# A change to a kernel

A Trainium2 kernel in raw Bass. Each change is traced through the code before it is run; then its result is given, and at the end why.

## The inputs

From the reference program:

~~~python
kernel_name = 'mk_hybrid_d1_jaxref_r4_53d7ef'
~~~

The reference program's inputs, by name, type and shape:

~~~text
L0_attn_a_X: float32 [2, 2048, 256]
L0_attn_a_ln1_w: float32 [2, 256]
L0_attn_a_ln1_b: float32 [2, 256]
L0_attn_a_ln2_w: float32 [2, 256]
L0_attn_a_ln2_b: float32 [2, 256]
L0_attn_a_WQ: float32 [2, 8, 256, 32]
L0_attn_a_WK: float32 [2, 8, 256, 32]
L0_attn_a_WV: float32 [2, 8, 256, 32]
L0_attn_a_gn_w: float32 [2, 256]
L0_attn_a_gn_b: float32 [2, 256]
L0_attn_a_WG: float32 [2, 256, 256]
L0_attn_a_WO: float32 [2, 256, 256]
L0_attn_a_ffn_w1: float32 [2, 256, 1024]
L0_attn_a_ffn_b1: float32 [2, 1024]
L0_attn_a_ffn_w2: float32 [2, 1024, 256]
L0_attn_a_ffn_b2: float32 [2, 256]
L0_attn_b_Wq: float32 [256, 256]
L0_attn_b_Wk: float32 [64, 256]
L0_attn_b_Wv: float32 [64, 256]
L0_attn_b_Wo: float32 [256, 256]
L0_attn_b_q_gain: float32 [16]
L0_attn_b_pair_mix: float32 [8, 2, 2]
L0_ffn_w_up: float32 [1024, 256]
L0_ffn_w_down: float32 [256, 1024]
~~~

## The kernel

This version passes the check below. Parts that the changes do not touch are left out, as marked.

~~~python
from contextlib import ExitStack
import numpy as np
import concourse.bass as bass
from concourse import mybir
F32 = mybir.dt.float32
F32R = mybir.dt.float32r
BF16 = mybir.dt.bfloat16
ALU = mybir.AluOpType
ACT = mybir.ActivationFunctionType
AX = mybir.AxisListType
P = 128
D = 256
KD = D // P
FF = 1024
MF = FF // P
B, S = 2, 2048
L = 2
T = B * S
NT = T // P
TB = 4
NB = NT // TB
BT = TB * P
EPS = 1e-5
def at_least(eng, sem, value):
    if isinstance(value, int) and value <= 0:
        return
    eng.wait_ge(sem, value)
def apart(eng, waited):
    eng.sem_inc(waited, 1)
# ... lines 30 to 39 left out
def live(idx, total):
    return not isinstance(idx, int) or 0 <= idx < total
def high_half(nc, job):
    src, hi, _ = job
    return nc.scalar.activation(hi, src, ACT.Copy)
def low_half(nc, job):
    src, hi, lo = job
    return nc.vector.tensor_tensor(lo, src, hi.bitcast(F32), ALU.subtract)
# ... lines 48 to 51 left out
def final_block(b):
    return isinstance(b, int) and b == NB - 1
# ... lines 54 to 57 left out
def ffn(nc, name, X, ident, lane, *, up, down, norm=None, hidden_bias=None, out_bias=None,
# ... lines 59 to 62 left out
    with ExitStack() as c:
        def sb(n, shape, dt=F32):
            return c.enter_context(nc.sbuf_tensor(f"{name}_{n}", shape, dt))
        def sem(n):
            return nc.alloc_semaphore(f"{name}_{n}")
        def bank(n):
            return c.enter_context(nc.psum_tensor(f"{name}_{n}", [P, BT], F32))
# ... lines 70 to 72 left out
        xn, xt, xt_hi, xt_lo, mv, scale = lane
# ... lines 74 to 76 left out
        if ternary:
# ... lines 78 to 82 left out
            rms = sb("rms", [P, 2, TB])
            inv_rms = sb("inv_rms", [P, 2, TB])
            sqp = bank("sqp")
            tp = [bank("tp0")] * KD
        else:
            tp = [bank(f"tp{k}") for k in range(KD)]
# ... lines 89 to 103 left out
        pool_waited, dve_waited = sem("pool_waited"), sem("dve_waited")
        prefetched = sem("prefetched")
        hi_done = sem("hi_done")
        v_cleared = sem("v_cleared")
        v_summed, v_centred = sem("v_summed"), sem("v_centred")
# ... lines 109 to 114 stand in the diff
        work_done = sem("work_done")
        scale_done = sem("scale_done")
# ... lines 117 to 120 left out
        xt_ready = sem("xt_ready")
# ... lines 122 to 125 left out
        pool_sq = sem("pool_sq")
        act_sq = sem("act_sq")
        sq_added = sem("sq_added")
# ... lines 129 to 133 left out
        rms_work = sem("rms_work")
# ... lines 135 to 146 left out
        KNOWN = 2 if ready else 0
        at_first, at_second = (3, 5) if ternary else (1, 4)
        POOL_SQUARES, ACT_SQUARES = (3, 5), (0, 1, 2, 4, 6, 7)
        POOL_SQ, ACT_SQ = len(POOL_SQUARES), len(ACT_SQUARES)
        def squares_until(pieces, m):
# ... lines 152 to 157 stand in the diff
            return X[:, bass.ds(TB * (b - NB) + t if last_block(b) or after_last(b) else TB * b + t, n), :]
        def fresh(b):
            return live(b, TOTAL) and not (ready and at_start(b))
        def unmeasured(b):
            return live(b, MEASURED) and not (isinstance(b, int) and b < KNOWN)
# ... lines 163 to 204 left out
        def _(pool):
# ... lines 206 to 212 left out
            if ready:
                pool.sem_inc(work_done, KNOWN * (5 if ternary else 1))
                pool.sem_inc(scale_done, KNOWN)
            if window is not None:
                nc.gpsimd.memset(window["minus_half"][:, :], -0.5)
                nc.gpsimd.memset(window["padded"][:, :, :, :, :], 0.0)
                nc.gpsimd.memset(window["kt"][:, :, :, :], 0.0)
                nc.gpsimd.memset(window["v_odd"][:, :, :, WD:SEG], 1.0)
                nc.gpsimd.memset(window["v_even"][:, :, :, :], 0.0).then_inc(v_cleared, 1)
                pool.wait_ge(v_cleared, 1)
                nc.gpsimd.memset(window["v_even"][:, :, :, WD:SEG], 1.0)
            def window_gain():
                gain = window["gain"]
# ... lines 226 to 232 stand in the diff
                if ternary or next_norm == "ternary" and (last_block(b) or after_last(b)):
                    squared_scales(b, k)
# ... lines 235 to 238 left out
                apart(pool, pool_waited)
                nc.gpsimd.tensor_scalar(work[:, 0, :], mv[:, k, :, 1], EPS, None, ALU.add).then_inc(work_done, 1)
# ... lines 241 to 243 left out
            def squared_scales(b, k):
# ... lines 245 to 247 left out
                apart(pool, pool_waited)
                nc.gpsimd.tensor_scalar(work[:, 0, :], var, EPS, None, ALU.add).then_inc(work_done, 1)
                nc.gpsimd.tensor_tensor(work[:, 1, :], var, powers[:, 1, :], ALU.pow).then_inc(work_done, 1)
# ... lines 251 to 256 left out
                apart(pool, pool_waited)
                nc.gpsimd.tensor_scalar(work[:, 0, :], work[:, 2, :], 1e-8, None, ALU.mult).then_inc(work_done, 1)
# ... lines 259 to 281 left out
            def add_squares(b, m):
                if m in (2, 4):
                    pool.wait_ge(pool_sq, POOL_SQ * b + squares_until(POOL_SQUARES, m + 1))
                pool.wait_ge(act_sq, ACT_SQ * b + squares_until(ACT_SQUARES, m + 1))
                nc.gpsimd.tensor_tensor(h_sq[:, m, :], h_sq[:, m, :], h_sq[:, m + 1, :], ALU.add).then_inc(sq_added, 1)
# ... lines 287 to 293 left out
            def add_constants(b, i, k):
# ... lines 295 to 301 left out
                apart(pool, pool_waited)
                nc.gpsimd.tensor_tensor(blk, blk, out_bias[:, :].unsqueeze(1).to_broadcast([P, TB, D]),
                                        ALU.add).then_inc(added, 1)
            def body(i):
                for k in range(2):
# ... lines 307 to 316 left out
                    if live(b, NB):
                        add_squares(b, 0)
                        pool_square(b, 3)
                        add_squares(b, 2)
                    if unmeasured(g):
                        if window is not None and last_block(g):
                            plain_scale(g, k)
                        else:
                            squared_scales(g, k)
                    if live(b - 1, NB):
# ... lines 327 to 333 stand in the diff
        @block.vector
        def _(dve):
            def statistics(b, t):
                if t == 0:
                    at_least(dve, mv_done, b)
                    if window is not None and last_block(b):
                        dve.wait_ge(y_done, YD * (NB // 2 + 1))
                nc.vector.bn_stats(stats[:, t, :], rows(b, t).rearrange("p o d -> p (o d)")).then_inc(stats_done, 1)
            def aggregate(b, k):
# ... lines 343 to 345 left out
                apart(dve, dve_waited)
# ... lines 347 to 411 left out
            def ternary_piece(k):
                j, cols = k // 8, slice(BT * (k // 2 % 4), BT * (k // 2 % 4 + 1))
                src, out = make_ternary[j]
# ... lines 415 to 420 left out
                nc.vector.scalar_tensor_tensor(out=out[:, cols], in0=src[:, cols], scalar=limit[:, 0, j:j + 1],
                                               in1=below[:, :], op0=ALU.is_gt, op1=ALU.subtract).then_inc(made, 1)
            def mix_weights(step):
                wo, mix, out_hi, out_lo = window["wo"], window["mix"], window["out_hi"], window["out_lo"]
                for a in range(2):
# ... lines 426 to 430 left out
                    if step == 1:
                        dve.wait_ge(mix_first, a + 1)
                        nc.vector.scalar_tensor_tensor(out=mixed[:, 1, a, :], in0=wo[:, 1, :],
                                                       scalar=mix[:, 1, a:a + 1], in1=mixed[:, 0, a, :],
                                                       op0=ALU.mult, op1=ALU.add).then_inc(mix_whole, 1)
                    if step == 2:
                        dve.wait_ge(mix_whole, a + 1)
                        nc.vector.tensor_copy(out_hi[:, a, :], mixed[:, 1, a, :]).then_inc(mix_high, 1)
                    if step == 3:
# ... lines 440 to 451 stand in the diff
                                            ).then_inc(w_added, 1)
# ... lines 453 to 456 left out
                if g == 2 and window is not None and m >= 4:
                    mix_weights(m - 4)
                if g == 3 and window is not None and m == 5:
# ... lines 460 to 464 left out
            def body(i):
                for k in range(2):
                    g = 2 * i + k
                    b = g - 2
                    for m in range(MF):
                        if m == 0 and not ternary and fresh(g - 1):
# ... lines 471 to 475 left out
                        if m == 0 and ternary and fresh(g - 1):
# ... lines 477 to 483 stand in the diff
                            statistics(g, 2 * m - 1)
# ... lines 485 to 492 left out
            if ready:
                dve.sem_inc(stats_done, KNOWN * TB)
                dve.sem_inc(mv_done, KNOWN)
                dve.sem_inc(xn_done, 1)
                dve.sem_inc(xt_ready, KD)
            skewed(dve, body, N, first=2, last=2)
        @block.scalar
        def _(act):
# ... lines 501 to 513 left out
            def act_square(b, m):
                act.wait_ge(h_read, MF * b + m + 1)
                at_least(act, sq_used if m < MF // 2 else sums_full, b)
                nc.scalar.activation(h_sq[:, m, :], h[:, m % R, :], ACT.Square).then_inc(act_sq, 1)
            def inputs(b, j, k):
                act.wait_ge(tp_full, KD * b + j + 1)
                at_least(act, h_full, MF * (b - 1))
                if ternary:
                    nc.scalar.activation(xt_hi[:, k, j, :], tp[j][:, :], ACT.Copy).then_inc(xt_read, 1)
# ... lines 523 to 525 left out
                for out in (xt[:, j, :], xt_hi[:, k, j, :]):
                    if last_block(b) and next_norm == "ternary":
                        last = nc.scalar.activation(out, tp[j][:, :], ACT.Copy)
                    else:
                        last = nc.scalar.activation(out, tp[j][:, :], ACT.Identity,
                                                    bias=ln[:, 1, j:j + 1], scale=ln[:, 0, j:j + 1])
                last.then_inc(xt_read, 1)
            def sums_out(b):
# ... lines 534 to 540 stand in the diff
                        act.wait_ge(v_centred, 1)
                if g == 3 and m < len(halves):
                    high_half(nc, halves[m]).then_inc(hi_done, 1)
                if g == 2 and m >= 4 and make_ternary:
# ... lines 545 to 549 left out
                    src = make_ternary[j][0][:, 2 * BT * half:2 * BT * (half + 1)]
                    nc.scalar.activation(h_dump[:, :], src, ACT.Abs, accum_out=w_sums[:, j, half:half + 1]
                                         ).then_inc(w_summed, 1)
            def body(i):
                for k in range(2):
                    g = 2 * i + k
                    b = g - 2
                    for m in range(MF):
                        if live(b, NB):
# ... lines 559 to 565 stand in the diff
                        if m == 4 and ternary and live(b - 1, NB):
                            sums_out(b - 1)
                        if isinstance(g, int):
                            for_next_stage(g, m)
            if ready:
                act.sem_inc(xt_read, KD)
# ... lines 572 to 575 left out
        def _(pe):
            up_passes = [(xt_hi, w) for w in up] + [(xt_lo, up[0])]
            down_passes = [(h_hi, w) for w in down] + [(h_lo, down[0])]
            def up_product(b, m, k):
                if m == 0:
                    pe.wait_ge(xt_ready, KD * (b + 1))
                at_least(pe, h_read, MF * b + m - 1)
                todo = [(j, x, w) for j in range(KD) for x, w in up_passes]
# ... lines 584 to 602 left out
            def transposes(b, j):
                pe.wait_ge(xn_done, b + 1)
                if ternary:
                    at_least(pe, xt_ready, KD * b + j)
                else:
                    at_least(pe, xt_read, KD * (b - 1) + j + 1)
                for t in range(TB):
                    last = nc.tensor.transpose(tp[j][:, t * P:(t + 1) * P], xn[:, t, j * P:(j + 1) * P], ident[:, :])
# ... lines 611 to 619 stand in the diff
                if half == 0:
                    at_least(pe, ms_done, b)
                for m in pieces:
                    for t in range(TB):
                        last = nc.tensor.matmul(sqp[SEG * t:SEG * (t + 1), 0:P], ones[:, :], h_sq[:, m, t * P:(t + 1) * P],
                                                start=(half == 0 and m == 0), stop=(half == 1 and m == pieces[-1]))
                last.then_inc(sums_full if half else sq_used, 1)
# ... lines 627 to 632 stand in the diff
                pe.wait_ge(xt_read, KD * 2 + 1)
                nc.tensor.matmul(tp[0][:, 0:2], all_ones[:, :], w_total[:, :], start=True, stop=True
# ... lines 635 to 637 left out
            if ready:
                pe.sem_inc(tp_full, KD)
            def body(i):
                for k in range(2):
                    g = 2 * i + k
                    b = g - 2
                    for m in range(MF):
                        if live(b, NB):
                            up_product(b, m, k)
                        if ternary and m == (1 if last_block(b) else 3) and live(b - 1, NB):
# ... lines 648 to 661 stand in the diff
                            weight_total()
            skewed(pe, body, N, first=2, last=2)
H, HD = 8, 32
# ... lines 665 to 667 left out
def retention_tables():
# ... lines 669 to 675 left out
        return np.repeat(m, 2, axis=-1)
# ... lines 677 to 679 left out
    rotary = np.stack([cos, sin], 1).reshape(S // P, P, 2, 2, HD).transpose(1, 0, 2, 3, 4)
# ... lines 681 to 692 left out
def retention(nc, name, X, ident, lane, *, qkv, gate, out_w, norm, gn, rotary, decay, group_eps, carry, state_decay,
              causal, loads=(), halves=(), next_norm=None, first=None):
    with ExitStack() as c:
        def sb(n, shape, dt=F32):
            return c.enter_context(nc.sbuf_tensor(f"{name}_{n}", shape, dt))
        def sem(n):
            return nc.alloc_semaphore(f"{name}_{n}")
# ... lines 700 to 706 left out
        minus_half = sb("minus_half", [P, 2 * H])
        xn, xt, xt_hi, xt_lo, mv, next_scale = lane
# ... lines 709 to 726 left out
        pj = [c.enter_context(nc.psum_tensor(f"{name}_pj{k}", [P, BT], F32)) for k in range(2)]
# ... lines 728 to 736 left out
        pool_waited, dve_waited = sem("pool_waited"), sem("dve_waited")
# ... lines 738 to 746 left out
        xt_ready = sem("xt_ready")
# ... lines 748 to 751 left out
        v_done = sem("v_done")
# ... lines 753 to 765 left out
        sq_done = sem("sq_done")
        sq_sum_done = sem("sq_sum_done")
# ... lines 768 to 777 left out
        U = 2 * TB
        N = NT // U
        NH = NT // 2
# ... lines 781 to 783 left out
        def rows(i, at, t, n=1):
# ... lines 785 to 787 left out
        def fresh(b):
            return live(b, TOTAL) and not (first is None and at_start(b))
# ... lines 790 to 1301 left out
WH, WKV, WD = 16, 4, 16
WIN = 64
NC = P // WIN
PAIRS = WH // WKV // 2
SEG = 32
MASKED = -1e30
def window_tables():
# ... lines 1309 to 1312 left out
    tab = np.stack([np.concatenate([cos, cos], 1), np.concatenate([sin, -sin], 1)], 1)
    tab = tab.reshape(S // P, P, 2, WD).transpose(1, 0, 2, 3)
    n = (np.arange(P) % WIN)[:, None]
    m = np.arange(WIN)[None, :]
    own, before = np.where(m <= n, 0.0, MASKED), np.where(m > n, 0.0, MASKED)
    none = np.full((P, WIN), MASKED)
    mask = np.zeros((P, 2, NC, PAIRS, P))
    for v, b in ((0, none), (1, before)):
        mask[:, v, 0] = np.concatenate([own, b], 1)[:, None, :]
# ... lines 1322 to 1328 stand in the diff
            return c.enter_context(nc.sbuf_tensor(f"{name}_{n}", shape, dt))
        def sem(n):
            return nc.alloc_semaphore(f"{name}_{n}")
        NH = WH + WKV
        QKV = (WH + 2 * WKV) * WD
# ... lines 1334 to 1338 left out
        next_xn, _, lane_hi, lane_lo, next_mv, next_scale = lane
        next_stats = sb("next_stats", [P, 2 * TB, 6])
# ... lines 1341 to 1351 stand in the diff
        pt = sb("probs_t", [P, WKV, NC * PAIRS, P])
        y_cols = sb("y_cols", [P, NC * PAIRS, P])
        inv = sb("inv", [P, 2, NC * PAIRS * WKV])
        yn = sb("yn", [P, NC, PAIRS * WKV * WD])
        yt_hi = sb("yt_hi", [P, 2, NC, WIN], F32R)
        yt_lo = sb("yt_lo", [P, 2, NC, WIN], F32R)
        sc = c.enter_context(nc.psum_tensor(f"{name}_sc", [P, WKV, BT], F32))
        wide = c.enter_context(nc.psum_tensor(f"{name}_wide", [P, BT], F32))
        tp = c.enter_context(nc.psum_tensor(f"{name}_tp", [P, BT], F32))
        pj = c.enter_context(nc.psum_tensor(f"{name}_pj", [P, BT], F32))
        tr = c.enter_context(nc.psum_tensor(f"{name}_tr", [P, BT], F32))
        pool_waited, dve_waited = sem("pool_waited"), sem("dve_waited")
# ... lines 1364 to 1373 left out
        xt_ready = sem("xt_ready")
        qkv_full = sem("qkv_full")
        raw_done = sem("raw_done")
        sq_done = sem("sq_done")
        sq_sum_done = sem("sq_sum_done")
        rms_work = sem("rms_work")
        rms_done = sem("rms_done")
        rot_done = sem("rot_done")
        rot_sum_done = sem("rot_sum_done")
        v_work = sem("v_work")
        v_done = sem("v_done")
        padded_done = sem("padded_done")
# ... lines 1386 to 1406 left out
        U = R
        N = NT // U
        C0 = 1
# ... lines 1410 to 1415 stand in the diff
            at = k - lag
            return bass.ds((U // 2) * i + at // 2 + (NT // 2) * (at % 2), 1)
        @block.gpsimd
        def _(pool):
            for k, e in enumerate((0.5, -1.0)):
                nc.gpsimd.memset(powers[:, k, :], e).then_inc(powers_set, 1)
# ... lines 1422 to 1427 stand in the diff
                apart(pool, pool_waited)
                nc.gpsimd.tensor_scalar(next_work[:, 0, :], var, EPS, None, ALU.add).then_inc(next_work_done, 1)
                nc.gpsimd.tensor_tensor(next_work[:, 1, :], var, powers[:, 0, :], ALU.pow).then_inc(next_work_done, 1)
                pool.wait_ge(next_work_done, 2)
                nc.gpsimd.tensor_tensor(next_work[:, 2, :], next_work[:, 0, :], powers[:, 0, :], ALU.pow
                                        ).then_inc(next_work_done, 1)
                pool.wait_ge(next_work_done, 3)
                apart(pool, pool_waited)
# ... lines 1436 to 1441 left out
                nc.gpsimd.tensor_tensor(next_scale.rearrange("p k t -> p (k t)"), next_work[:, 2, :], powers[:, 1, :],
                                        ALU.pow).then_inc(next_scale_done, 1)
            def norm_scale(n, k):
                pool.wait_ge(mv_done, n + 1)
                at_least(pool, xn_done, n - 1)
                apart(pool, pool_waited)
                nc.gpsimd.tensor_scalar(work[:, :], mv[:, k % 2, 1:2], EPS, None, ALU.add).then_inc(eps_added, 1)
# ... lines 1449 to 1451 left out
            def values(n, k):
# ... lines 1453 to 1455 left out
                v_cols = raw[:, k % 2, NH * WD:QKV].rearrange("p (g d) -> p g d", g=WKV)
                apart(pool, pool_waited)
                nc.gpsimd.tensor_copy(v_odd[:, r, :, 0:WD], v_cols).then_inc(v_work, 1)
                pool.wait_ge(v_work, 2 * n + 1)
                apart(pool, pool_waited)
                nc.gpsimd.tensor_copy(v_even[0:WIN, r, :, 0:WD], v_cols[0:WIN]).then_inc(v_work, 1)
                pool.wait_ge(v_work, 2 * n + 2)
                apart(pool, pool_waited)
                nc.gpsimd.tensor_copy(v_even[WIN:P, (r + 2) % R, :, 0:WD], v_cols[WIN:P]).then_inc(v_done, 1)
                pool.wait_ge(v_done, n + 1)
            def head_scales(n):
                pool.wait_ge(sq_sum_done, n + 1)
                apart(pool, pool_waited)
                nc.gpsimd.tensor_scalar(rms[:, 0, :], sq_sum[:, :], 1.0 / WD, 1e-6, ALU.mult, ALU.add
                                        ).then_inc(rms_work, 1)
                pool.wait_ge(rms_work, 2 * n + 1)
                nc.gpsimd.tensor_tensor(rms[:, 1, :], rms[:, 0, :], minus_half[:, :], ALU.pow
                                        ).then_inc(rms_work, 1)
                pool.wait_ge(rms_work, 2 * n + 2)
                at_least(pool, padded_done, n)
                nc.gpsimd.tensor_tensor(rms[:, 2, :], rms[:, 1, :], gain[:, :], ALU.mult).then_inc(rms_done, 1)
            def even_keys(n, k):
# ... lines 1478 to 1480 left out
                apart(pool, pool_waited)
                nc.gpsimd.tensor_copy(kt[:, r, 2, :], kt[:, r, 0, :])
                nc.gpsimd.tensor_copy(kt[:, (r + 2) % R, 3, :], kt[:, r, 1, :]).then_inc(kt_moved, 1)
# ... lines 1484 to 1494 stand in the diff
                    if isinstance(n, int) and n == NT + 2:
# ... lines 1496 to 1498 left out
        def _(dve):
            dve.sem_inc(yt_ready, C0)
# ... lines 1501 to 1506 stand in the diff
            def next_aggregate():
                flat = next_mv.rearrange("p k t c -> p (k t) c")
                dve.wait_ge(next_stats_done, 2 * TB)
                apart(dve, dve_waited)
# ... lines 1511 to 1522 left out
            def statistics(n, i, k):
# ... lines 1524 to 1527 left out
                apart(dve, dve_waited)
# ... lines 1529 to 1540 left out
            def rotate(n, i, k, lag):
# ... lines 1542 to 1544 left out
                src = raw[:, at % 2, 0:NH * WD].rearrange("p (h d) -> p h d", h=NH)
                tab = win_rotary[:, bass.ds((U // 2) * i + at // 2, 1), :, :].rearrange(
                    "p o f d -> p (o f) d")
                hd = WD // 2
# ... lines 1549 to 1555 left out
            def square_sums(n):
                dve.wait_ge(sq_done, n + 1)
                at_least(dve, rms_work, 2 * n)
                nc.vector.tensor_reduce(sq_sum[:, :], sq[:, :].rearrange("p (h d) -> p h d", h=NH),
                                        axis=AX.X, op=ALU.add).then_inc(sq_sum_done, 1)
# ... lines 1561 to 1571 left out
            def row_max(n, g):
# ... lines 1573 to 1575 left out
                nc.vector.tensor_reduce(minus_top[:, g, :], sc[:, g, :].rearrange("p (c m) -> p c m", m=P),
                                        axis=AX.X, op=ALU.max, negate=True).then_inc(top_done, 1)
            def divide(n, k):
                dve.wait_ge(back_full, n + 1)
                rows = wide[:, :].rearrange("p (c e) -> p c e", e=SEG)
                nc.vector.reciprocal(inv[:, k % 2, :], rows[:, :, WD]).then_inc(inv_done, 1)
                dve.wait_ge(inv_done, n + 1)
                at_least(dve, yt_full, C0 + n)
                nc.vector.tensor_tensor(yn[:, :, :].rearrange("p c (e d) -> p (c e) d", d=WD), rows[:, :, 0:WD],
                                        inv[:, k % 2, :].unsqueeze(2).to_broadcast([P, NC * PAIRS * WKV, WD]),
                                        ALU.mult).then_inc(yn_done, 1)
# ... lines 1587 to 1592 left out
            def residual(n, i, k, lag):
                dve.wait_ge(wo_full, C0 + n + 1)
                x_row = X[:, row(i, k, lag), :].rearrange("p o d -> p (o d)")
                nc.vector.tensor_tensor(x_row, pj[:, 0:D], x_row, ALU.add).then_inc(wo_done, 1)
            def body(i):
                for k in range(U):
                    n = U * i + k
                    if live(n - 6, NT):
# ... lines 1601 to 1607 stand in the diff
                    if live(n - 4, NT):
                        for g in range(WKV):
# ... lines 1610 to 1620 stand in the diff
                        next_input_low(1)
                    if live(n - 6, NT):
                        residual(n - 6, i, k, 6)
                    if fresh(n):
                        statistics(n, i, k)
                    if isinstance(n, int) and n == NT:
# ... lines 1627 to 1636 left out
        def _(act):
# ... lines 1638 to 1647 left out
            def raw_out(n, k):
                act.wait_ge(qkv_full, n + 1)
                at_least(act, rot_done, n - 1)
                at_least(act, v_done, n - 1)
                nc.scalar.activation(raw[:, k % 2, :], pj[:, 0:QKV], ACT.Copy).then_inc(raw_done, 1)
                at_least(act, sq_sum_done, n)
                nc.scalar.activation(sq[:, :], pj[:, 0:NH * WD], ACT.Square).then_inc(sq_done, 1)
# ... lines 1655 to 1679 left out
            def next_input_high(j):
                act.wait_ge(next_tp_full, j + 1)
                act.wait_ge(qkv_full, NT)
                nc.scalar.activation(lane_hi[:, 0, j, :], sc[:, j, :], ACT.Copy).then_inc(next_hi_done, 1)
            def body(i):
                for k in range(U):
# ... lines 1686 to 1695 left out
                        probs_out(n - 5, 3)
                    if live(n - 4, NT):
# ... lines 1698 to 1705 stand in the diff
                    if live(n - 5, NT):
                        columns_out(n - 5)
                    if live(n - 4, NT):
                        exponential(n - 4, 3)
                        probs_out(n - 4, 0)
                    if isinstance(n, int) and n == NT + 4:
# ... lines 1712 to 1717 stand in the diff
        def _(pe):
# ... lines 1719 to 1724 stand in the diff
                for t in range(TB):
                    last = nc.tensor.transpose(sc[:, j, t * P:(t + 1) * P], next_xn[:, t, j * P:(j + 1) * P], ident[:, :])
# ... lines 1727 to 1739 left out
            def three(out, x, w):
                todo = [(j, a, b) for j in range(KD) for a, b in ((0, 0), (0, 1), (1, 0))]
# ... lines 1742 to 1744 left out
            def project(n, k):
                pe.wait_ge(xt_ready, n + 1)
                if live(n - 5, NT):
                    pe.wait_ge(wo_done, C0 + n - 4)
                else:
                    at_least(pe, sq_done, n)
                xs = (lane_hi, lane_lo)
                three(pj[:, 0:QKV], lambda a, j: xs[a][:, 0, j, slot(k)], lambda b, j: qkv[b][:, j, :]
                      ).then_inc(qkv_full, 1)
# ... lines 1754 to 1839 left out
            def body(i):
                for k in range(U):
# ... lines 1842 to 1857 left out
                        transpose_probs(n - 5, 3)
                    if here:
# ... lines 1860 to 1867 stand in the diff
                    if past:
                        weighted(n - 5, k - 5)
# ... lines 1870 to 1883 left out
def hybrid_block(nc, d, out):
    x_blocks = d["x"].rearrange("(b q) d -> b q d", q=BT)
    out_blocks = out.rearrange("(b q) d -> b q d", q=BT)
    with ExitStack() as ctx:
        def sb(n, shape, dt=F32, at=ctx):
            return at.enter_context(nc.sbuf_tensor(n, shape, dt))
# ... lines 1890 to 1893 left out
        X = sb("X", [P, NT, D])
# ... lines 1895 to 1899 left out
        xt_hi = sb("xt_hi", [P, 2, KD, BT], F32R)
        xt_lo = sb("xt_lo", [P, 2, KD, BT], F32R)
# ... lines 1902 to 1916 left out
        win_stage, at = {}, 0
# ... lines 1918 to 1927 left out
        with ExitStack() as c:
            tabs = {n: sb(n, list(d[n].shape), at=c)
                    for n in ("rotary", "decay", "group_eps", "carry", "state_decay", "causal")}
            qkv = pair("qkv", [P, KD, 3 * D], c)
# ... lines 1932 to 1935 left out
            def pieces(stage, w, at):
# ... lines 1937 to 1945 left out
            early = [(whole(kept[n]), d[n]) for n in ("ident", "ln1")]
# ... lines 1947 to 1950 left out
            for layer in range(L):
                last = layer == L - 1
                with nc.cleanup_on_exit():
                    retention(nc, f"ret{layer}", X, ident, lane, qkv=qkv, gate=gate, out_w=out_w,
                              norm=kept["ln1"][:, layer], gn=kept["gn"][:, layer], loads=ffn_stages[layer],
                              halves=ffn_halves[layer], next_norm=kept["ln2"][:, layer],
                              first=None if layer else dict(x=d["x"], early=early, weights=ret_stages[0], tables=tables,
                                                            halves=ret_halves[0], values=values[0]), **tabs)
                with nc.cleanup_on_exit():
                    ffn(nc, f"ffn{layer}", X, ident, lane, up=up, down=down, norm=kept["ln2"][:, layer],
# ... lines 1961 to 1963 left out
                        halves=() if last else ret_halves[layer + 1], values=None if last else values[layer + 1],
                        make_ternary=make_ternary if last else (),
                        next_norm="ternary" if last else kept["ln1"][:, layer + 1])
        win_qkv = pair("win_qkv", [P, KD, (WH + 2 * WKV) * WD], ctx)
        win_out = pair("win_out", [P, 2, D], ctx)
        gain_at = sum(int(np.prod(win_stage[n][1].shape[1:])) for n in ("win_wqkv", "win_wo", "pair_mix"))
        gain = staging[:, gain_at:gain_at + WH + WKV]
        NH = WH + WKV
# ... lines 1972 to 1983 stand in the diff
                             win_rotary=win_stage["win_rotary"][0], **for_window)
        with nc.cleanup_on_exit():
            ffn(nc, "ternary_ffn1", X, ident, lane, up=(up_t,), down=(down_t,), out_dram=out_blocks)
# ... lines 1987 to 2027 left out
~~~

## The check

Each version is built for the chip and then run in the instruction-level simulator with its race detector on. The run must end, and the outputs must be finite and agree with the reference within bounds. A version can fail by a data race, a semaphore race, a deadlock, NaN or inf, wrong values, a read of memory that it has not written, or a refusal by the build. The simulator fills memory that was never written with NaN and refuses most reads of bytes that still belong to an earlier tile.

## Change 1, to the kernel above

~~~diff
--- before.py
+++ after.py
@@ -109,6 +109,10 @@
         w_summed, w_added, total_done = sem("w_summed"), sem("w_added"), sem("total_done")
         limit_done, below_done, made = sem("limit_done"), sem("below_done"), sem("made")
         mix_first, mix_whole, mix_high, ones_set = sem("mix_first"), sem("mix_whole"), sem("mix_high"), sem("ones_set")
+        lo_done, gain_set = sem("lo_done"), sem("gain_set")
+        qkv_full, raw_done, sq_done, values_done = sem("qkv_full"), sem("raw_done"), sem("sq_done"), sem("values_done")
+        sq_sum_done, head_work, head_scaled = sem("sq_sum_done"), sem("head_work"), sem("head_scaled")
+        rot_done, rot_sum_done = sem("rot_done"), sem("rot_sum_done")
         powers_set = sem("powers_set")
         stats_done = sem("stats_done")
         mv_done = sem("mv_done")
@@ -152,6 +156,10 @@
             return sum(p <= m for p in pieces)
         pieces_at = {at: k for k, at in enumerate([(3, m) for m in (5, 6, 7)] + [(NB, m) for m in (1, 2, 4, 5, 6, 7)] +
                                                   [(NB + 1, m) for m in range(1, 8)])}
+        def second(g):
+            return 4 if window is not None and isinstance(g, int) and g == NB + 1 else at_second
+        def adds_late(b):
+            return window is not None and final_block(b)
         def rows(b, t=0, n=1):
             if window is not None and last_block(b):
                 return X[:, bass.ds(t // 2 + NT // 2 * (t % 2), n), :]
@@ -226,7 +234,31 @@
                 pool.wait_ge(prefetched, 16 * len(loads))
                 nc.gpsimd.memset(gain[:, WH:WH + WKV], 1.0)
                 apart(pool, pool_waited)
-                nc.gpsimd.tensor_scalar(gain[:, 0:WH], gain[:, 0:WH], WD ** -0.5, None, ALU.mult)
+                nc.gpsimd.tensor_scalar(gain[:, 0:WH], gain[:, 0:WH], WD ** -0.5, None, ALU.mult).then_inc(gain_set, 1)
+            def first_head_scales():
+                rms = window["rms"]
+                pool.wait_ge(gain_set, 1)
+                pool.wait_ge(sq_sum_done, 1)
+                apart(pool, pool_waited)
+                nc.gpsimd.tensor_scalar(rms[:, 0, :], window["sq_sum"][:, :], 1.0 / WD, 1e-6, ALU.mult, ALU.add
+                                        ).then_inc(head_work, 1)
+                pool.wait_ge(head_work, 1)
+                nc.gpsimd.tensor_tensor(rms[:, 1, :], rms[:, 0, :], window["minus_half"][:, :], ALU.pow
+                                        ).then_inc(head_work, 1)
+                pool.wait_ge(head_work, 2)
+                nc.gpsimd.tensor_tensor(rms[:, 2, :], rms[:, 1, :], window["gain"][:, :], ALU.mult).then_inc(head_scaled, 1)
+            def first_values(n):
+                pool.wait_ge(raw_done, n + 1)
+                v_cols = window["raw"][:, n, (WH + WKV) * WD:].rearrange("p (g d) -> p g d", g=WKV)
+                apart(pool, pool_waited)
+                nc.gpsimd.tensor_copy(window["v_odd"][:, n, :, 0:WD], v_cols).then_inc(values_done, 1)
+                pool.wait_ge(values_done, 3 * n + 1)
+                apart(pool, pool_waited)
+                nc.gpsimd.tensor_copy(window["v_even"][0:WIN, n, :, 0:WD], v_cols[0:WIN]).then_inc(values_done, 1)
+                pool.wait_ge(values_done, 3 * n + 2)
+                apart(pool, pool_waited)
+                nc.gpsimd.tensor_copy(window["v_even"][WIN:P, n + 2, :, 0:WD], v_cols[WIN:P]).then_inc(values_done, 1)
+                pool.wait_ge(values_done, 3 * n + 3)
             def work_before(b):
                 return 5 * b if ternary else NB + 5 * (b - NB) if after_last(b) else b
             def scales(b, k):
@@ -327,7 +359,13 @@
                         rows_rms(b - 1)
                     if live(b, NB):
                         pool_square(b, 5)
-                        add_squares(b, 4)
+                        if not adds_late(b):
+                            add_squares(b, 4)
+                    if window is not None and final_block(b):
+                        first_head_scales()
+                    if window is not None and final_block(b - 1):
+                        for n in range(2):
+                            first_values(n)
                     if window is not None and at_third(g):
                         window_gain()
             skewed(pool, body, N, first=2, last=2)
@@ -440,12 +478,44 @@
                         dve.wait_ge(mix_high, a + 1)
                         nc.vector.tensor_tensor(out_lo[:, a, :], mixed[:, 1, a, :], out_hi[:, a, :].bitcast(F32),
                                                 ALU.subtract)
+            def first_square_sums():
+                dve.wait_ge(sq_done, 1)
+                nc.vector.tensor_reduce(window["sq_sum"][:, :], window["sq"][:, :].rearrange("p (h d) -> p h d", d=WD),
+                                        axis=AX.X, op=ALU.add).then_inc(sq_sum_done, 1)
+            def first_rotate():
+                dve.wait_ge(raw_done, 1)
+                heads, hd, rot = WH + WKV, WD // 2, window["rot"]
+                src = window["raw"][:, 0, 0:heads * WD].rearrange("p (h d) -> p h d", h=heads)
+                tab = window["rotary"][:, 0, :, :]
+                nc.vector.tensor_tensor(rot[:, 0, :, :], src, tab[:, 0, :].unsqueeze(1).to_broadcast([P, heads, WD]),
+                                        ALU.mult)
+                for o in range(2):
+                    last = nc.vector.tensor_tensor(
+                        rot[:, 1, :, o * hd:(o + 1) * hd], src[:, :, (1 - o) * hd:(2 - o) * hd],
+                        tab[:, 1, o * hd:(o + 1) * hd].unsqueeze(1).to_broadcast([P, heads, hd]), ALU.mult)
+                last.then_inc(rot_done, 1)
+            def first_pad():
+                heads, rot = WH + WKV, window["rot"]
+                dve.wait_ge(rot_done, 1)
+                nc.vector.tensor_tensor(rot[:, 0, :, :], rot[:, 0, :, :], rot[:, 1, :, :], ALU.add).then_inc(rot_sum_done, 1)
+                dve.wait_ge(v_cleared, 1)
+                dve.wait_ge(head_scaled, 1)
+                dve.wait_ge(rot_sum_done, 1)
+                nc.vector.tensor_tensor(
+                    window["padded"][:, 0, :, :, 0:WD].rearrange("p c g d -> p (c g) d"), rot[:, 0, :, :],
+                    window["rms"][:, 2, :].unsqueeze(2).to_broadcast([P, heads, WD]), ALU.mult)
             def for_next_stage(g, m):
+                if g == NB + 1 and window is not None and m == 7:
+                    first_square_sums()
+                if g == NB + 2 and window is not None and m == 3:
+                    first_rotate()
+                if g == NB + 2 and window is not None and m == 6:
+                    first_pad()
                 if g == 2 and m == 4 and values is not None:
                     centre_values()
                 if g == 3 and m < len(halves):
                     dve.wait_ge(hi_done, m + 1)
-                    low_half(nc, halves[m])
+                    low_half(nc, halves[m]).then_inc(lo_done, 1)
                 if g == 3 and m == 0 and make_ternary:
                     dve.wait_ge(w_summed, 4)
                     nc.vector.tensor_tensor(w_total[:, :], w_sums[:, :, 0], w_sums[:, :, 1], ALU.add
@@ -477,7 +547,7 @@
                             normalise(g - 1, 1 - k)
                         if m == at_first and fresh(g - 1):
                             input_low(g - 1, 0, 1 - k)
-                        if m == at_second and fresh(g - 1):
+                        if m == second(g) and fresh(g - 1):
                             input_low(g - 1, 1, 1 - k)
                         if 1 <= m < 3 and unmeasured(g):
                             statistics(g, 2 * m - 2)
@@ -534,7 +604,16 @@
                 act.wait_ge(sums_full, b + 1)
                 at_least(act, ms_full, b)
                 nc.scalar.activation(sq_sums[:, :], sqp[:, 0:P], ACT.Copy, scale=1.0 / FF).then_inc(sums_moved, 1)
+            def first_raw(n):
+                act.wait_ge(qkv_full, n + 1)
+                nc.scalar.activation(window["raw"][:, n, :], tp[0][:, 0:(WH + 2 * WKV) * WD], ACT.Copy).then_inc(raw_done, 1)
+                at_least(act, sq_sum_done, n)
+                nc.scalar.activation(window["sq"][:, :], tp[0][:, 0:(WH + WKV) * WD], ACT.Square).then_inc(sq_done, 1)
             def for_next_stage(g, m):
+                if g == NB + 1 and window is not None and m == 5:
+                    first_raw(0)
+                if g == NB + 2 and window is not None and m == 5:
+                    first_raw(1)
                 if g == 3 and m == 0 and halves:
                     act.wait_ge(prefetched, 16 * len(loads))
                     if values is not None:
@@ -559,7 +638,7 @@
                             hidden(b, m)
                         if m == at_first and fresh(g - 1):
                             inputs(g - 1, 0, 1 - k)
-                        if m == at_second and fresh(g - 1):
+                        if m == second(g) and fresh(g - 1):
                             inputs(g - 1, 1, 1 - k)
                         if ternary and m in ACT_SQUARES and live(b, NB):
                             act_square(b, m)
@@ -611,9 +690,10 @@
                 last.then_inc(tp_full, 1)
             def square_sums(b, half):
                 if half == 1 and final_block(b):
-                    pe.wait_ge(sq_added, 4 * b + 3)
+                    pe.wait_ge(sq_added, 4 * b + (2 if adds_late(b) else 3))
                     pe.wait_ge(act_sq, ACT_SQ * (b + 1))
-                    pieces = (4, 6, 7)
+                    pe.wait_ge(pool_sq, POOL_SQ * (b + 1))
+                    pieces = (4, 5, 6, 7) if adds_late(b) else (4, 6, 7)
                 else:
                     pe.wait_ge(sq_added, 4 * b + 2 * (half + 1))
                     pieces = (4 * half, 4 * half + 2)
@@ -627,6 +707,16 @@
             def transpose_sums(b):
                 pe.wait_ge(sums_moved, b + 1)
                 nc.tensor.transpose(sqp[:, 0:P], sq_sums[:, :], ident[:, :]).then_inc(ms_full, 1)
+            def first_project(n):
+                pe.wait_ge(lo_done, KD)
+                pe.wait_ge(xt_ready, KD * (NB + 1))
+                at_least(pe, sq_done, n)
+                qkv = window["qkv"]
+                todo = [(j, x, w) for j in range(KD) for x, w in ((xt_hi, qkv[0]), (xt_hi, qkv[1]), (xt_lo, qkv[0]))]
+                for at, (j, x, w) in enumerate(todo):
+                    last = nc.tensor.matmul(tp[0][:, 0:(WH + 2 * WKV) * WD], x[:, NB % 2, j, n * P:(n + 1) * P], w[:, j, :],
+                                            start=(at == 0), stop=(at == len(todo) - 1))
+                last.then_inc(qkv_full, 1)
             def weight_total():
                 pe.wait_ge(ones_set, 1)
                 pe.wait_ge(w_added, 1)
@@ -648,14 +738,18 @@
                             square_sums(b - 1, 1)
                         if m == at_first and fresh(g - 1):
                             transposes(g - 1, 0)
-                        if m == at_second and fresh(g - 1):
+                        if m == second(g) and fresh(g - 1):
                             transposes(g - 1, 1)
                         if ternary and m == 5 and live(b - 1, NB):
                             transpose_sums(b - 1)
+                        if window is not None and final_block(b - 1) and m == 5:
+                            first_project(1)
                         if ternary and m == 7 and live(b, NB):
                             square_sums(b, 0)
                         if m >= 2 and live(b, NB):
                             down_product(b, m - 2, k)
+                        if window is not None and final_block(b) and m == 5:
+                            first_project(0)
                         if m < 2 and live(b - 1, NB):
                             down_product(b - 1, m + MF - 2, 1 - k)
                         if at_third(g) and m == 2 and make_ternary:
@@ -1322,7 +1416,7 @@
         mask[:, v, 1] = np.concatenate([before, own], 1)[:, None, :]
     return {"win_rotary": np.ascontiguousarray(tab, np.float32), "win_masks": mask.astype(np.float32)}
 def window_attention(nc, name, X, ident, lane, *, qkv, out_w, gain, win_rotary, masks, ident_b, ident_r, minus_half,
-                     padded, kt, v_odd, v_even):
+                     padded, kt, v_odd, v_even, raw, sq, sq_sum, rms, rot):
     R = 4
     with ExitStack() as c:
         def sb(n, shape, dt=F32):
@@ -1341,11 +1435,6 @@
         next_work = sb("next_work", [P, 3, 2 * TB])
         powers = sb("powers", [P, 2, 2 * TB])
         table_set = sb("table_set", [P, 1])
-        raw = sb("raw", [P, 2, QKV])
-        sq = sb("sq", [P, NH * WD])
-        sq_sum = sb("sq_sum", [P, NH])
-        rms = sb("rms", [P, 3, NH])
-        rot = sb("rot", [P, 2, NH, WD])
         qt = sb("qt", [P, 2, PAIRS, NC, P])
         minus_top = sb("minus_top", [P, WKV, NC * PAIRS], F32R)
         pr = sb("probs", [P, WKV, NC * PAIRS, P])
@@ -1410,6 +1499,10 @@
         block = c.enter_context(nc.Block())
         def fresh(n):
             return live(n, NT) and not (isinstance(n, int) and n < TB)
+        def made(n, tiles):
+            return isinstance(n, int) and n < tiles
+        def early(n):
+            return isinstance(n, int) and n == 1
         def slot(at):
             return slice(P * (at % TB), P * (at % TB + 1))
         def row(i, k, lag):
@@ -1422,6 +1515,10 @@
             pool.wait_ge(powers_set, 2)
             pool.sem_inc(eps_added, TB)
             pool.sem_inc(scale_done, TB)
+            pool.sem_inc(rms_work, 2)
+            pool.sem_inc(rms_done, 1)
+            pool.sem_inc(v_work, 4)
+            pool.sem_inc(v_done, 2)
             def next_scales():
                 var = next_mv.rearrange("p k t c -> p (k t) c")[:, :, 1]
                 pool.wait_ge(next_mv_done, 1)
@@ -1484,11 +1581,11 @@
             def body(i):
                 for k in range(U):
                     n = U * i + k
-                    if live(n - 4, NT):
+                    if live(n - 4, NT) and not made(n - 4, 2):
                         values(n - 4, k - 4)
                     if live(n - 3, NT):
                         even_keys(n - 3, k - 3)
-                    if live(n - 2, NT):
+                    if live(n - 2, NT) and not made(n - 2, 1):
                         head_scales(n - 2)
                     if fresh(n):
                         norm_scale(n, k)
@@ -1501,6 +1598,8 @@
             dve.sem_inc(wo_done, C0)
             for ready in (stats_done, mv_done, xn_done, xt_ready):
                 dve.sem_inc(ready, TB)
+            for ready in (sq_sum_done, rot_done, rot_sum_done, padded_done):
+                dve.sem_inc(ready, 1)
             def next_statistics(tiles):
                 for t in tiles:
                     nc.vector.bn_stats(next_stats[:, t, :], X[:, t, :]).then_inc(next_stats_done, 1)
@@ -1601,7 +1700,7 @@
                         divide(n - 6, k - 6)
                     if fresh(n - 2):
                         input_low(n - 2, k - 2)
-                    if live(n - 3, NT):
+                    if live(n - 3, NT) and not made(n - 3, 1):
                         pad(n - 3, k - 3)
                     if isinstance(n, int) and n == NT + 5:
                         next_input_low(0)
@@ -1610,11 +1709,11 @@
                             row_max(n - 4, g)
                     if live(n - 6, NT):
                         output_low(n - 6)
-                    if live(n - 2, NT):
+                    if live(n - 2, NT) and not made(n - 2, 1):
                         square_sums(n - 2)
                     if fresh(n - 1):
                         normalise(n - 1, i, k, 1)
-                    if live(n - 2, NT):
+                    if live(n - 2, NT) and not made(n - 2, 1):
                         rotate(n - 2, i, k, 2)
                         rotary_sum(n - 2)
                     if isinstance(n, int) and n == NT + 5:
@@ -1698,8 +1797,10 @@
                         exponential(n - 4, 0)
                     if live(n - 6, NT):
                         output_high(n - 6)
-                    if live(n - 2, NT):
+                    if live(n - 2, NT) and not made(n - 2, 3):
                         raw_out(n - 2, k - 2)
+                    if early(n - 2):
+                        raw_out(2, 2)
                     if live(n - 4, NT):
                         exponential(n - 4, 1)
                         exponential(n - 4, 2)
@@ -1712,6 +1813,8 @@
                         next_input_high(0)
                         next_input_high(1)
             act.sem_inc(xt_hi_done, TB)
+            act.sem_inc(raw_done, 2)
+            act.sem_inc(sq_done, 2)
             nc.scalar.activation(table_set[:, :], ident[:, 0:1], ACT.Exp)
             skewed(act, body, N, first=2, last=2)
         @block.tensor
@@ -1719,6 +1822,7 @@
             pe.sem_inc(wo_full, C0)
             pe.sem_inc(yt_full, C0)
             pe.sem_inc(tp_full, TB)
+            pe.sem_inc(qkv_full, 2)
             def next_transposes(j):
                 pe.wait_ge(next_xn_done, 1)
                 pe.wait_ge(exp_done, WKV * NT)
@@ -1860,8 +1964,10 @@
                         lower(n - 4, 0)
                     if six:
                         transpose_outputs(n - 6)
-                    if live(n - 2, NT):
+                    if live(n - 2, NT) and not made(n - 2, 3):
                         project(n - 2, k - 2)
+                    if early(n - 2):
+                        project(2, 2)
                     if here:
                         lower(n - 4, 1)
                         lower(n - 4, 2)
@@ -1972,12 +2078,15 @@
         for_window = dict(masks=sb("win_masks", [P, 2, NC * PAIRS * P], BF16), ident_b=sb("win_ident_b", [P, P], BF16),
                           ident_r=sb("win_ident_r", [P, P], F32R), minus_half=sb("win_minus_half", [P, NH]),
                           padded=sb("win_padded", [P, 2, NH // WKV, WKV, SEG]), kt=sb("win_kt", [P, 4, 4, WIN]),
-                          v_odd=sb("win_v_odd", [P, 4, WKV, SEG]), v_even=sb("win_v_even", [P, 4, WKV, SEG]))
+                          v_odd=sb("win_v_odd", [P, 4, WKV, SEG]), v_even=sb("win_v_even", [P, 4, WKV, SEG]),
+                          raw=sb("win_raw", [P, 2, (WH + 2 * WKV) * WD]), sq=sb("win_sq", [P, NH * WD]),
+                          sq_sum=sb("win_sq_sum", [P, NH]), rms=sb("win_rms", [P, 3, NH]), rot=sb("win_rot", [P, 2, NH, WD]))
         with nc.cleanup_on_exit():
             ffn(nc, "ternary_ffn0", X, ident, lane, up=(up_t,), down=(down_t,), loads=list(win_stage.values()),
                 halves=[(win_stage["win_wqkv"][0][:, j, :], win_qkv[0][:, j, :], win_qkv[1][:, j, :]) for j in range(KD)],
                 window=dict(wo=win_stage["win_wo"][0], mix=win_stage["pair_mix"][0], out_hi=win_out[0],
-                            out_lo=win_out[1], gain=gain, win_masks=win_stage["win_masks"][0], **for_window),
+                            out_lo=win_out[1], gain=gain, win_masks=win_stage["win_masks"][0], qkv=win_qkv,
+                            rotary=win_stage["win_rotary"][0], **for_window),
                 next_norm="window")
         with nc.cleanup_on_exit():
             window_attention(nc, "wa", X, ident, lane, qkv=win_qkv, out_w=win_out, gain=gain,
~~~

### Trace

1. Hunks in order.
- 109: new ffn semaphores (`lo_done`, `gain_set`, `qkv_full`, `raw_done`, `sq_done`, `values_done`, `sq_sum_done`, `head_work`, `head_scaled`, `rot_done`, `rot_sum_done`).
- 152: `second(g)` is 4 at g = NB+1 = 9 with a window; `adds_late(b)` holds for b = 7.
- 226: `gain_set`; Pool `first_head_scales`, `first_values` (rms, v_odd, v_even).
- 327: Pool skips `add_squares(7, 4)` and calls the new helpers at g = 9 and g = 10.
- 440: DVE `first_square_sums` (9,7), `first_rotate` (10,3), `first_pad` (10,6); `lo_done`.
- 477, 559, 648: second input half moved to m = 4 at g = 9.
- 534: ACT `first_raw` at (9,5) and (10,5), reading `tp[0]`.
- 611: final `square_sums` takes pieces 4,5,6,7.
- 627, 648: PE `first_project` into `tp[0]` at (9,5) and (10,5).
- 1322, 1341, 1972: raw, sq, sq_sum, rms, rot move out to the caller.
- 1410 to 1860: window stage gets preset counts, skips finished tiles, and moves tile 2's projection to n = 3.

2. Numbers: NB = 32/4 = 8, KD = 2, MF = 8. In the ternary ffn `tp = [bank("tp0")] * KD`, so `tp[0]` and `tp[1]` are one bank. QKV = 24·16 = 384 fp32 columns, within 512.

3. Is `tp[0]` free when `first_project(0)` writes it? At g = 9, block 8 is transposed at m = 3 (j = 0) and m = 4 (j = 1). `transposes(8, 1)` waits `xt_ready >= 17`. `first_project(0)` waits `xt_ready >= KD * (NB + 1)` = 18, the increment of `input_low(8, 1)`. The body of `input_low` is left out. The printed `transposes` uses `xt_ready` as the release of the shared bank in the ternary case, and 18 is the last count of block 8. The same wait covers the reads of `xt_hi[:, 0, ...]` and `xt_lo[:, 0, ...]`: at g = 9, k = 1, the slot is 1 − k = 0 = NB % 2. The weights are covered by `lo_done >= 2`, each low half following `hi_done`. TOTAL is not printed, so whether block 9 is transposed at g = 10 cannot be read off.

4. `first_project(1)` waits `sq_done >= 1`, raised by the Square of `first_raw(0)`. The Copy before it also reads `tp[0]` and raises `raw_done`. The Trainium skill, "PSUM — Partial Sum Buffer", states that the ScalarE queue is strict FIFO, and the passing `project` releases `pj` by `sq_done` in the same way. DVE does not touch `tp[0]` after count 18, so only PE and ACT share the bank there.

5. Cycle at g = 9? PE (9,4): `up_product(7,4)`, `transposes(8,1)`. ACT (9,4): `hidden`, `inputs(8,1)` needs `tp_full >= 18`, given. DVE (9,4): `input_low`, giving 18. PE (9,5): `down_product(7,3)`, then `first_project(0)`. ACT (9,5) `first_raw(0)` waits `qkv_full >= 1`; PE needs nothing from ACT past m = 4 for it. ACT then squares, `at_least(act, sq_sum_done, 0)` emits nothing. DVE (9,7) sums after `sq_done >= 1`. Pool at the end of g = 9 waits `gain_set` (raised at `at_third(g)`, earlier) and `sq_sum_done >= 1`. DVE up to (9,7) would block only on Pool work placed before that point. The chain is forward throughout.

6. Final squares. `sq_added` before block 7 is 28; `add_squares(7,0)` and `(7,2)` bring it to 30 = 4·7+2. The dropped add was the third, matching the old 4b+3. PE now reads pieces 4, 6, 7 under `act_sq >= 48` and piece 5 under `pool_sq >= 16`. Sum 4+5+6+7 is unchanged, and `stop` still falls on piece 7. For `ternary_ffn1` the pieces remain (4,6,7) and `pool_sq >= 16` is met by `pool_square(7,5)`. The dropped `pool.wait_ge` lines guarded only the dropped add.

7. g = 10. DVE (10,3) `first_rotate` waits `raw_done >= 1` and reads raw slot 0. The rotary table came in with `prefetched`, which ACT waited on at g = 3, ahead of `raw_done`. Its three writes touch `rot[:,0]`, and the two halves of `rot[:,1]`: disjoint. `first_pad` waits `rot_done`, `head_scaled`, `rot_sum_done`, and `v_cleared`, which follows the `padded` memset on Pool. PE (10,5): `first_project(1)` needs only `sq_done >= 1`. ACT (10,5): writes raw slot 1, a different slot from DVE's read; `sq` is rewritten only after `sq_sum_done >= 1`.

8. Pool reads. `first_head_scales` reads `minus_half`, whose memset precedes `v_cleared`, which Pool waited on; `gain` is covered by `gain_set`, raised after the tail memset. `first_values(n)` waits `raw_done >= n+1`; counts run 1,2,3 then 4,5,6. `v_even[64:128, n+2]` equals `(r + 2) % R` for r = 0, 1. The last `v_even` memset of columns WD:SEG is disjoint from 0:WD. All operands are SBUF.

9. Presets in the window stage. Tile 0 is done through pad, tile 1 through raw, sq and values.
- Pool: `head_scales(1)` at n = 3 waits `sq_sum_done >= 2`, `rms_work` 2→3→4 meets 2n+1, 2n+2; `padded_done >= 1` preset. `values(2)` at n = 6: `v_work` 4→5→6, `v_done` 2→3.
- DVE: `square_sums(1)` waits `sq_done >= 2` and `rms_work >= 2`, both preset; it reads `sq` of tile 1, written by `first_raw(1)`.
- PE: presets give `qkv_full` 2; `project(2)` makes 3, `project(3)` makes 4.

10. The early tile 2, at n = 3 (i = 0, k = 3). `project(2, 2)` waits `xt_ready >= 3` (preset TB = 4) and `sq_done >= 2` (preset); `pj` holds no earlier projection. `slot(2)` is columns 256:384 of lane slot 0. `raw_out(2, 2)` waits `qkv_full >= 3`, `rot_done >= 1`, `v_done >= 1`. Slot 2 % 2 = 0 held tile 0, whose rotate and values ran in the ffn. Then `sq_sum_done >= 2` waits for DVE's `square_sums(1)` at n = 3, which needs nothing from ACT's later work. DVE `rotate(1)` reads slot 1 meanwhile. At n = 4 tile 2 is skipped on PE and ACT by `made(2, 3)`, while DVE's `square_sums(2)` finds `sq_done` = 3.

11. Tile 3 at n = 5: `project(3)` waits `sq_done >= 3`; `raw_out(3,3)` overwrites slot 1 after `rot_done >= 2` (rotate(1)) and `v_done >= 2` (preset, values(1) in the ffn). Does the output product into `pj` of tile 0 at n = 6 collide? PE runs `project(4)` there under `sq_done >= 4`, as before the change. Middle and last trips are untouched: `project(31)` gives 32 = NT, which `next_input_high` expects. `made` and `early` need integer n; `first=2` was already relied upon by `fresh`, and `skewed` is not printed. Tile 0's rotary index (U//2)·0+0 = 0 matches `tab`.

12. Space: the five buffers total 3072+1280+80+240+2560 = 7232 bytes per partition, now live during `ternary_ffn0`. The total cannot be formed from the printed lines. Eleven more semaphores sit against the 256 on the core, of which some are reserved.

13. Weighing. No printed line yields a fault. The riskiest new access is `first_project(0)` writing the shared bank `tp[0]`, closed by `pe.wait_ge(xt_ready, KD * (NB + 1))`; next is the reuse for tile 1, closed by `at_least(pe, sq_done, n)`. Open points are an unprinted TOTAL that would let block 9 transposes enter `tp[0]` at g = 10, the SBUF total, and the stage boundary. The forecast is a pass.

Verdict before the run: it passes the check (chance of passing: 66 in 100).

### Result

The version passed the check.

## Why change 1 passed

A near version failed with a data race:

~~~text
RaceCondition: Serialization hazard (Pool instruction with Q7 core 4 reading SBUF partitions 64-79 then Pool instruction with Q7 core 0 reading SBUF partitions 64-79): the earlier instruction is Pool instruction #431 and engine Pool is only synchronized with Pool instructions through #429 when the current instruction issues; two Q7 cores both reading, or both writing, the same 16 SBUF partitions at the same time can corrupt data and hang the Pool engine (seen on trn2 hardware). Make the Pool engine wait for the earlier instruction's completion before it issues the current one.
Earlier instruction:
[cut]
~~~

From that version to this one:

~~~diff
--- before.py
+++ after.py
@@ -252,7 +252,12 @@
                 v_cols = window["raw"][:, n, (WH + WKV) * WD:].rearrange("p (g d) -> p g d", g=WKV)
                 apart(pool, pool_waited)
-                nc.gpsimd.tensor_copy(window["v_odd"][:, n, :, 0:WD], v_cols)
-                nc.gpsimd.tensor_copy(window["v_even"][0:WIN, n, :, 0:WD], v_cols[0:WIN])
+                nc.gpsimd.tensor_copy(window["v_odd"][:, n, :, 0:WD], v_cols).then_inc(values_done, 1)
+                pool.wait_ge(values_done, 3 * n + 1)
+                apart(pool, pool_waited)
+                nc.gpsimd.tensor_copy(window["v_even"][0:WIN, n, :, 0:WD], v_cols[0:WIN]).then_inc(values_done, 1)
+                pool.wait_ge(values_done, 3 * n + 2)
+                apart(pool, pool_waited)
                 nc.gpsimd.tensor_copy(window["v_even"][WIN:P, n + 2, :, 0:WD], v_cols[WIN:P]).then_inc(values_done, 1)
+                pool.wait_ge(values_done, 3 * n + 3)
             def work_before(b):
                 return 5 * b if ternary else NB + 5 * (b - NB) if after_last(b) else b
~~~

The fragile place is `first_values`, three Pool copies out of `v_cols`. In a Pool compute instruction the Q7 cores are counted from the operand's start partition. The `v_odd` copy starts at partition 0, so core 4 reads partitions 64-79. The copy from `v_cols[WIN:P]` starts at WIN = 64, so core 0 reads those same partitions. This matches the near version's message, where #431 is likely the `v_odd` copy and the later instruction the `v_cols[WIN:P]` copy; the message does not name the pair.

The deciding rule comes from the message: two Q7 cores must not both read, or both write, the same 16 partitions at once. The Trainium skill, "GPSIMD Engine Reference", adds that consecutive Pool instructions are no barrier between cores and that a wait on the completion semaphore is one.

The near version issued the copies back to back. Here `pool.wait_ge(values_done, 3 * n + 1)` holds Pool until the `v_odd` copy completes, before either `v_even` copy issues. `pool.wait_ge(values_done, 3 * n + 3)` closes the reverse pair, core 0 and then core 4 in the `v_odd` copy of `first_values(1)`. Whether each of the three waits is needed singly is not run. In the passing kernel, `values` keeps the same three copies apart by its waits on `v_work` and `v_done`.

The trace in hindsight. One detail is false: step 11 writes `raw_out(3,3)`, but at n = 5 k is 1 and the call is `raw_out(3, -1)`; the slot, -1 % 2 = 1, is the same, so its conclusion stands. Step 8 came nearest to the cause: it counted `values_done` as 1,2,3 then 4,5,6, but never said which cores those waits keep apart. Step 13 named `first_project(0)` as the riskiest access, while the near version failed in `first_values`.

Steps 3 and 4 rested on the left-out `input_low` and `TOTAL`, step 5 on left-out DVE waits, step 8 on the unprinted `r`, step 11 on the unprinted `skewed`. Step 4 also leaned on the passing `project`.

The result settles the doubts of step 13 for the build and the simulator: the 7232 bytes fit, and no race was reported on `tp[0]` or at the stage boundary. Behaviour on the chip is not run.

To carry over. When a change adds consecutive Pool instructions whose operands start at different partitions, count the Q7 cores from each operand's start partition. Where two different cores would both read or both write the same 16 partitions, look for a completion wait between the instructions, also toward the Pool instruction that follows.
